# Loop-invariant index arithmetic and wait counts in the LSTM time loop, hoisted per group on the tensor, scalar and vector engines

A Trainium2 kernel in raw Bass, reviewed for correctness before it was run.

## The reference

~~~python
import numpy as np
import jax
import jax.numpy as jnp
def _softmax(x, axis=-1):
    return jax.nn.softmax(x, axis=axis)
def _gelu(x):
    return jax.nn.gelu(x, approximate=True)
def _silu(x):
    return jax.nn.silu(x)
def _sigmoid(x):
    return jax.nn.sigmoid(x)
def _layernorm(x, axis=-1, eps=1e-05):
    m = jnp.mean(x, axis=axis, keepdims=True)
    v = jnp.var(x, axis=axis, keepdims=True)
    return (x - m) / jnp.sqrt(v + eps)
def _scatter_add(tgt, idx, src, axis=0):
    return tgt.at[idx].add(src)
def _segment_sum(src, seg, n):
    return jax.ops.segment_sum(src, seg, n)
kernel_name = 'mk_cond_resid_d1_seqx_r2_7e819d'
def setup_inputs(seed: int=0):
    np.random.seed(seed)
    _w = jnp.asarray
    def _rec_inputs():
        import jax
        import jax.numpy as jnp
        _rk = jax.random.key(seed)
        x = -0.000125 + 0.9999 * jax.random.normal(jax.random.fold_in(_rk, 1), (8, 512, 512), jnp.float32)
        _lenS = 512 - jax.random.randint(jax.random.fold_in(_rk, 7), (8,), 0, max(1, 512 // 4) + 1, jnp.int32)
        _lenS2 = 512 - jax.random.randint(jax.random.fold_in(_rk, 8), (8,), 0, max(1, 512 // 4) + 1, jnp.int32)
        cond_1024 = -0.00493535 + 1.00056 * jax.random.normal(jax.random.fold_in(_rk, 11), (8, 512), jnp.float32)
        return (x, cond_1024)
    x, cond_1024 = _rec_inputs()
    def _L0_cond_setup():
        import jax, jax.numpy as jnp
        import numpy as np
        import math
        N, T, D, H = (64, 256, 512, 512)
        def lstm_forward(x, h0, Wx, Wh, b):
            Hd = h0.shape[1]
            xW = jnp.einsum('ntd,dg->ntg', x, Wx) + b
            c0 = jnp.zeros_like(h0)
            def step(carry, xw_t):
                prev_h, prev_c = carry
                a = xw_t + prev_h @ Wh
                i = jax.nn.sigmoid(a[:, :Hd])
                f = jax.nn.sigmoid(a[:, Hd:2 * Hd])
                o = jax.nn.sigmoid(a[:, 2 * Hd:3 * Hd])
                g = jnp.tanh(a[:, 3 * Hd:])
                next_c = f * prev_c + i * g
                next_h = o * jnp.tanh(next_c)
                return ((next_h, next_c), next_h)
            (_, _), hs = jax.lax.scan(step, (h0, c0), jnp.swapaxes(xW, 0, 1))
            return jnp.swapaxes(hs, 0, 1)
        key = jax.random.key(seed)
        k1, k2, k3, k4 = jax.random.split(key, 4)
        x = jax.random.normal(k1, (N, T, D), dtype=jnp.float32)
        h0 = jax.random.normal(k2, (N, H), dtype=jnp.float32)
        Wx = jax.random.normal(k3, (D, 4 * H), dtype=jnp.float32) / math.sqrt(D)
        Wh = jax.random.normal(k4, (H, 4 * H), dtype=jnp.float32) / math.sqrt(H)
        b = jnp.zeros((4 * H,), dtype=jnp.float32)
        return {'x': x, 'h0': h0, 'Wx': Wx, 'Wh': Wh, 'b': b}
    _L0_cond_all = _L0_cond_setup()
    _L0_cond_in = {k: v for k, v in _L0_cond_all.items() if k in ('Wx', 'Wh', 'b')}
    del _L0_cond_all
    return {'x': x, 'cond_1024': cond_1024, 'L0_cond_Wx': _L0_cond_in['Wx'], 'L0_cond_Wh': _L0_cond_in['Wh'], 'L0_cond_b': _L0_cond_in['b']}
def reference(x, cond_1024, L0_cond_Wx, L0_cond_Wh, L0_cond_b):
    import jax
    import jax.numpy as jnp
    def _L0_cond_ref(x, h0, Wx, Wh, b):
        import jax, jax.numpy as jnp
        import numpy as np
        import math
        N, T, D, H = (64, 256, 512, 512)
        def lstm_forward(x, h0, Wx, Wh, b):
            Hd = h0.shape[1]
            xW = jnp.einsum('ntd,dg->ntg', x, Wx) + b
            c0 = jnp.zeros_like(h0)
            def step(carry, xw_t):
                prev_h, prev_c = carry
                a = xw_t + prev_h @ Wh
                i = jax.nn.sigmoid(a[:, :Hd])
                f = jax.nn.sigmoid(a[:, Hd:2 * Hd])
                o = jax.nn.sigmoid(a[:, 2 * Hd:3 * Hd])
                g = jnp.tanh(a[:, 3 * Hd:])
                next_c = f * prev_c + i * g
                next_h = o * jnp.tanh(next_c)
                return ((next_h, next_c), next_h)
            (_, _), hs = jax.lax.scan(step, (h0, c0), jnp.swapaxes(xW, 0, 1))
            return jnp.swapaxes(hs, 0, 1)
        return lstm_forward(x, h0, Wx, Wh, b)
    x = x + _L0_cond_ref(x, cond_1024, L0_cond_Wx, L0_cond_Wh, L0_cond_b)
    return x
_drawn_inputs = setup_inputs
def setup_inputs(seed=0):
    import zlib
    import numpy as np
    out = dict(_drawn_inputs(seed))
    spreads = {'L0_cond_b': (0.0, 0.1)}
    factors = {}
    for name, (base, spread) in spreads.items():
        noise = np.random.default_rng([zlib.crc32(name.encode()), seed]).standard_normal(out[name].shape)
        drawn = base * np.exp(spread * noise) if base else spread * noise
        out[name] = jnp.asarray(drawn.astype(out[name].dtype))
    for name, factor in factors.items():
        out[name] = (out[name] * factor).astype(out[name].dtype)
    return out
~~~

## The kernel before

This version passed the check below.

~~~python
import concourse.bass as bass
from concourse import mybir
from contextlib import ExitStack
def lstm_residual_kernel(nc, x, h0, wx, wh, b, out):
    fp32, fp16, i32 = mybir.dt.float32, mybir.dt.float16, mybir.dt.int32
    ALU = mybir.AluOpType
    ACT = mybir.ActivationFunctionType
    AX = mybir.AxisListType
    ds = bass.ds
    P = 128
    N, T, D = x.shape
    H = wh.shape[0]
    K = H // P
    GATES = 4
    TILES = GATES * H // P
    CUTS = ((0, 1), (1, 3), (3, 4))
    CUT_TILE = (0, 4, 12)
    WIDTHS = tuple(e - f for f, e in CUTS)
    C = len(CUTS)
    ST = P // N
    BLOCKS = T // ST
    CHUNK_BLOCKS = 4
    CT = CHUNK_BLOCKS * ST
    CW = CT * N
    UNROLL = K
    GROUPS = ST // UNROLL
    RING = 2 * CT
    XRING = 16
    XT_RING = 2 * CHUNK_BLOCKS
    HRING = 2
    AHEAD = XT_RING
    PIECES = K
    FIRST_TILES = TILES + 1
    COLS = 2 * 2 * N
    assert K == 4 and GROUPS == PIECES and D == H and ST * N == P and CW == 512 and XRING * 2 == BLOCKS
    H_EXP, TOP_EXP, LEAST = 14, 14, 2.0 ** -60
    ONE_EXPONENT = 1 << 23
    BIAS = 127
    WH, WX, X, H0 = range(4)
    def cut_tiles(cut):
        return range(CUT_TILE[cut], CUT_TILE[cut] + GATES * WIDTHS[cut])
    def cut_raw(w, cut):
        return w.rearrange("p k (g c) -> p k g c", g=GATES)[:, :, :, CUTS[cut][0] * P:CUTS[cut][1] * P]
    def cut_columns(w, cut):
        tiles = cut_tiles(cut)
        return w[:, :, tiles[0] * P:(tiles[-1] + 1) * P].rearrange("p k (g c) -> p k g c", g=GATES)
    ctx = ExitStack()
    with ctx:
        def sb(name, shape, dt):
            return ctx.enter_context(nc.sbuf_tensor(name, shape, dt))
        def pb(name, shape, dt):
            return ctx.enter_context(nc.psum_tensor(name, shape, dt))
        def sem(name):
            return ctx.enter_context(nc.semaphore(name))
        wh_parts = sb("wh_parts", [P, 2, K, TILES * P], fp16)
        wh_hi, wh_lo = wh_parts[:, 0, :, :], wh_parts[:, 1, :, :]
        x_late = wh_parts[:, :, :, :].rearrange("p s k n -> p (s k n)").bitcast(fp32).rearrange("p (s d) -> p s d", d=D)
        wx_hi = sb("wx_hi", [P, K, TILES * P], fp16)
        wx_lo = sb("wx_lo", [P, K, TILES * P], fp16)
        proj = sb("proj", [P, RING, TILES, N], fp32)
        flat_proj = proj[:, :, :, :].rearrange("p t n b -> p (t n b)")
        wx_raw = flat_proj[:, 0:K * TILES * P].rearrange("p (k n) -> p k n", k=K)
        wh_raw = flat_proj[:, K * TILES * P:2 * K * TILES * P].rearrange("p (k n) -> p k n", k=K)
        x_rows = sb("x_rows", [P, XRING, D], fp32)
        x_scaled = sb("x_scaled", [P, D], fp32)
        x_parts = sb("x_parts", [P, 2, D], fp16)
        xt_hi = sb("xt_hi", [P, K, XT_RING * P], fp16)
        xt_lo = sb("xt_lo", [P, K, XT_RING * P], fp16)
        h_hist = sb("h_hist", [P, HRING, K, 2, N, ST], fp16)
        h_now = [sb(f"h_now{i}", [P, K, N], fp32) for i in range(2)]
        out_rows = sb("out_rows", [P, 2, D], fp32)
        h_parts = [sb(f"h_parts{i}", [P, K, 2, N], fp16) for i in range(2)]
        GC = [width * N for width in WIDTHS]
        gates = [sb(f"gates{v}", [P, (GATES + 1) * GC[v]], fp32) for v in range(C)]
        summed = [sb(f"summed{v}", [P, GATES * GC[v]], fp32) for v in range(C)]
        products = [sb(f"products{v}", [P, 2 * GC[v]], fp32) for v in range(C)]
        o_scaled = [sb(f"o_scaled{v}", [P, GC[v]], fp32) for v in range(C)]
        tanh_c = [sb(f"tanh_c{v}", [P, GC[v]], fp32) for v in range(C)]
        ident = sb("ident", [P, P], fp32)
        ident16 = sb("ident16", [P, P], fp16)
        ones = sb("ones", [P, P], fp32)
        b_rows = sb("b_rows", [TILES, P], fp32)
        b_scaled = sb("b_scaled", [P, TILES], fp32)
        h0_rows = sb("h0_rows", [N, H], fp32)
        h0_parts = sb("h0_parts", [P, K, 2, N], fp16)
        h0_sum = sb("h0_sum", [P, TILES, N], fp32)
        most = sb("most", [P, 4], fp32)
        most_parts = sb("most_parts", [P, 2 + 2 * K], fp32)
        top = sb("top", [4, 1], fp32)
        top_diag = sb("top_diag", [4, 4], fp32)
        power = sb("power", [P, 4], fp32)
        scale = sb("scale", [P, 4], fp32)
        half_scale = sb("half_scale", [P, 4], fp32)
        unit = sb("unit", [P, 1], fp32)
        bias_unit = sb("bias_unit", [P, 1], fp32)
        bias_unit_half = sb("bias_unit_half", [P, 1], fp32)
        proj_tmp = sb("proj_tmp", [P, 2], fp32)
        proj_unit = sb("proj_unit", [P, 1], fp32)
        h0_unit = sb("h0_unit", [P, 1], fp32)
        rec = [pb(f"rec{v}", [P, 512], fp32) for v in range(C)]
        p_proj = pb("p_proj", [P, CW], fp32)
        p_xt = pb("p_xt", [P, K * P], fp32)
        p_xt_low = pb("p_xt_low", [P, P], fp32)
        p_out = pb("p_out", [P, K * P], fp32)
        p_set = pb("p_set", [P, 512], fp32)
        def rec_parts(cut):
            return rec[cut][:, 0:GATES * WIDTHS[cut] * COLS].rearrange("p (n s b) -> p n s b", s=COLS // N, b=N)[:, :, 0:2, :]
        XT_BANKS = (p_xt, p_out)
        PROJ_BANKS = (p_proj, p_out)
        s_wx_in = [sem(f"wx_in{k}") for k in range(K)]
        s_wh_in = [sem(f"wh_in{k}") for k in range(K)]
        s_small_in = sem("small_in")
        s_x_late = sem("x_late")
        s_x_in = sem("x_in")
        s_consts = sem("consts")
        s_small_t = sem("small_t")
        s_most = sem("most_done")
        s_dve = sem("dve_setup")
        s_most_t = sem("most_t")
        s_top = sem("top_ready")
        s_power = sem("power_psum")
        s_scales = sem("scales_ready")
        s_wx_hi = sem("wx_hi_ready")
        s_wh_hi = sem("wh_hi_ready")
        s_wx_split = sem("wx_split")
        s_wh_split = sem("wh_split")
        s_h0_prod = sem("h0_prod")
        s_h0_added = sem("h0_added")
        s_bank_set = sem("bank_bits_set")
        s_x_scaled = sem("x_scaled")
        s_x_high = sem("x_high_part")
        s_x_parts = sem("x_parts_ready")
        s_xt_psum = sem("xt_psum")
        s_xt_hi = sem("xt_hi_ready")
        s_xt = sem("xt_lo_ready")
        s_proj_psum = sem("proj_psum")
        s_proj = sem("proj_ready")
        s_seeded = sem("seeded")
        s_rec = [sem(f"rec{v}") for v in range(C)]
        s_h = [sem(f"h{v}") for v in range(C)]
        s_summed = sem("summed_ready")
        s_gates = sem("gates_ready")
        s_products = sem("products_ready")
        s_cell = sem("cell_ready")
        s_tanh_c = sem("tanh_c_ready")
        s_h_made = sem("h_made")
        s_h_kept = sem("h_kept")
        s_out_psum = sem("out_psum")
        s_out_rows = sem("out_rows_ready")
        s_stored = sem("stored")
        PROJ, XT, OUT = 1, 2, 4
        xt_end = BLOCKS - AHEAD
        proj_end = BLOCKS - CHUNK_BLOCKS
        SEGMENTS = [(0, 1, PROJ | XT), (1, xt_end, PROJ | XT | OUT),
                    (xt_end, proj_end, PROJ | OUT), (proj_end, BLOCKS, OUT)]
        block = ctx.enter_context(nc.Block())
        @block.sync
        def _(sp):
            for k in range(K):
                sp.dma_start(wx_raw[:, k, :], wx[k * P:(k + 1) * P, :]).then_inc(s_wx_in[k], 16)
            sp.dma_start(b_rows[:, :], b.rearrange("(n c) -> n c", c=P)).then_inc(s_small_in, 16)
            sp.dma_start(h0_rows[:, :], h0).then_inc(s_small_in, 16)
            for n in range(N):
                sp.dma_start(x_late[n * ST:(n + 1) * ST, :, :],
                             x[n, XRING * ST:, :].rearrange("(s t) d -> t s d", t=ST)).then_inc(s_x_late, 16)
            for n in range(N):
                sp.dma_start(x_rows[n * ST:(n + 1) * ST, :, :],
                             x[n, 0:XRING * ST, :].rearrange("(s t) d -> t s d", t=ST)).then_inc(s_x_in, 16 * 6)
            for k in range(K):
                sp.dma_start(wh_raw[:, k, :], wh[k * P:(k + 1) * P, :]).then_inc(s_wh_in[k], 16)
            def store(blk):
                sp.wait_ge(s_out_rows, (blk + 1) * PIECES + 1)
                for n in range(N):
                    sp.dma_start(out[n, ds(blk * ST, ST), :],
                                 out_rows[n * ST:(n + 1) * ST, ds(blk % 2, 1), :].rearrange("p s d -> p (s d)")
                                 ).then_inc(s_stored, 16)
            with sp.Fori(0, XRING) as blk:
                store(blk)
                for n in range(N):
                    sp.dma_start(x_rows[n * ST:(n + 1) * ST, ds(blk % XRING, 1), :].rearrange("p s d -> p (s d)"),
                                 x[n, ds((blk + XRING) * ST, ST), :]).then_inc(s_x_in, 16)
            with sp.Fori(XRING, BLOCKS) as blk:
                store(blk)
            sp.wait_ge(s_stored, 16 * N * BLOCKS + 1)
        @block.gpsimd
        def _(pool):
            nc.gpsimd.memset(ident[:, :], 0.0).then_inc(s_consts, 1)
            pool.wait_ge(s_consts, 1)
            nc.gpsimd.affine_select(out=ident[:, :], in_=ident[:, :], compare_op=ALU.not_equal, fill=1.0,
                                    base=0, pattern=[[-1, P]], channel_multiplier=1).then_inc(s_consts, 1)
            nc.gpsimd.memset(ones[:, :], 1.0).then_inc(s_consts, 1)
            pool.wait_ge(s_consts, 3)
            nc.gpsimd.tensor_copy(ident16[:, :], ident[:, :]).then_inc(s_consts, 1)
            def split_x(blk):
                nc.gpsimd.tensor_tensor(x_scaled[:, :], x_rows[:, ds(blk % XRING, 1), :].rearrange("p s d -> p (s d)"),
                                        scale[:, X:X + 1].broadcast_to([P, D]), ALU.mult).then_inc(s_x_scaled, 1)
                pool.wait_ge(s_xt_psum, blk * PIECES)
                pool.wait_ge(s_x_scaled, blk - XT_RING + 1)
                nc.gpsimd.tensor_tensor(x_parts[:, 0, :], x_scaled[:, :], ones[:, 0:1].broadcast_to([P, D]), ALU.mult).then_inc(s_x_high, 1)
                pool.wait_ge(s_x_high, blk - XT_RING + 1)
                nc.gpsimd.tensor_tensor(x_parts[:, 1, :], x_scaled[:, :], x_parts[:, 0, :], ALU.subtract
                                        ).then_inc(s_x_parts, 1)
                pool.wait_ge(s_x_parts, blk - XT_RING + 1)
            pool.wait_ge(s_scales, 1)
            for cut in range(C):
                for g0, g1, by in ((0, 3, half_scale), (3, 4, scale)):
                    i = nc.gpsimd.tensor_scalar(cut_columns(wh_hi, cut)[:, :, g0:g1, :], cut_raw(wh_raw, cut)[:, :, g0:g1, :],
                                                by[:, WH:WH + 1], None, ALU.mult)
            i.then_inc(s_wh_hi, 1)
            with pool.Fori(XT_RING, XRING) as blk:
                split_x(blk)
            with pool.Fori(XRING, BLOCKS) as blk:
                pool.wait_ge(s_x_in, 16 * N * (blk - XRING + 7))
                split_x(blk)
        @block.tensor
        def _(pe):
            def transpose_x(bank, rows):
                for k in range(K):
                    t = nc.tensor.transpose(bank[:, k * P:(k + 1) * P], rows[:, k * P:(k + 1) * P], ident[:, :])
                t.then_inc(s_xt_psum, PIECES)
            def transpose_x_piece(blk, k):
                pe.wait_ge(s_x_parts, blk - XT_RING + 1)
                pe.wait_ge(s_xt_hi, blk * PIECES + k)
                pe.wait_ge(s_xt, blk * PIECES + k)
                for part, bank in enumerate((p_xt, p_xt_low)):
                    t = nc.tensor.matmul(bank[:, 0:P], x_parts[:, part, ds(k * P, P)], ident16[:, :], start=True, stop=True)
                t.then_inc(s_xt_psum, 1)
            def transpose_h(blk, k, to):
                for part in range(2):
                    rows = h_hist[:, ds(blk % HRING, 1), ds(k, 1), part, :, :].rearrange("p r k b t -> p (r k b t)")
                    t = nc.tensor.matmul(to, rows, ident16[:, :], start=(part == 0), stop=(part == 1))
                return t
            def project(tile, k, bank=p_proj):
                w_col = ds((tile % TILES) * P, P)
                x_col = ds(((tile // TILES) % 2) * CW, CW)
                for i, (w, xt) in enumerate(((wx_hi, xt_hi), (wx_hi, xt_lo), (wx_lo, xt_hi))):
                    m = nc.tensor.matmul(bank[:, :], w[:, k, w_col], xt[:, k, x_col],
                                         start=(k == 0 and i == 0), stop=(k == K - 1 and i == 2))
                if k == K - 1:
                    m.then_inc(s_proj_psum, 1)
            def recur(cut, of, parts, first=0, end=None):
                for i, n in list(enumerate(cut_tiles(cut)))[first:end]:
                    for k in range(*CUTS[of]):
                        for w in (wh_hi, wh_lo):
                            m = nc.tensor.matmul(rec[cut][:, i * COLS:(i + 1) * COLS], w[:, k, n * P:(n + 1) * P],
                                                 parts[:, k, :, :].rearrange("p s b -> p (s b)")
                                                 .unsqueeze(1).broadcast_to([P, COLS // (2 * N), 2 * N]),
                                                 start=False, stop=True, skip_group_check=True)
                return m
            pe.wait_ge(s_consts, 4)
            pe.wait_ge(s_small_in, 32)
            nc.tensor.transpose(p_set[:, 0:TILES], b_rows[:, :], ident[0:TILES, 0:TILES])
            for k in range(K):
                t = nc.tensor.transpose(p_set[:, TILES + k * N:TILES + (k + 1) * N],
                                        h0_rows[:, k * P:(k + 1) * P], ident[0:N, 0:N])
            t.then_inc(s_small_t, 1)
            for bank in rec:
                for n in range(2):
                    m = nc.tensor.matmul(bank[:, n * P:(n + 1) * P], ident[:, :], ident[:, :],
                                         start=(n == 0), stop=True, skip_group_check=True)
            m.then_inc(s_bank_set, 1)
            pe.wait_ge(s_most, 1)
            nc.tensor.transpose(p_out[0:4, 0:P], most[:, :], ident[:, :]).then_inc(s_most_t, 1)
            pe.wait_ge(s_top, 1)
            nc.tensor.matmul(p_out[:, P:P + 4], ones[0:4, :], top_diag[:, :], start=True, stop=True).then_inc(s_power, 1)
            pe.wait_ge(s_x_in, 16 * N * 6)
            for blk in range(XT_RING):
                pe.wait_ge(s_scales, 1) if blk < 2 else pe.wait_ge(s_xt, (blk - 1) * PIECES)
                transpose_x(XT_BANKS[blk % 2], x_rows[:, blk, :])
            def project_tile(tile, i):
                for k in range(K):
                    project(tile, k, PROJ_BANKS[i])
            pe.wait_ge(s_xt, XT_RING * PIECES)
            pe.wait_ge(s_wx_split, 1)
            for i in range(2):
                project_tile(i, i)
            for cut in range(C):
                tiles = cut_tiles(cut)
                pe.wait_ge(s_wx_split, cut + 1)
                with pe.Fori(max(tiles[0], 2) // 2, min(tiles[-1] + 1, TILES - 2) // 2) as pair:
                    for i in range(2):
                        pe.wait_ge(s_proj, pair * 2 + i - 1)
                        project_tile(pair * 2 + i, i)
            pe.wait_ge(s_wh_split, 1)
            for n in range(TILES):
                for k in range(K):
                    for i, w in enumerate((wh_hi, wh_lo)):
                        m = nc.tensor.matmul(p_set[:, n * 2 * N:(n + 1) * 2 * N], w[:, k, n * P:(n + 1) * P],
                                             h0_parts[:, k, :, :].rearrange("p s b -> p (s b)"),
                                             start=(k == 0 and i == 0), stop=(k == K - 1 and i == 1))
            m.then_inc(s_h0_prod, 1)
            for tile in range(TILES - 2, TILES + 1):
                pe.wait_ge(s_proj, tile - 1)
                project_tile(tile, tile % 2)
            pe.wait_ge(s_seeded, 1)
            for first, end, parts in SEGMENTS:
                with pe.Fori(first, end) as blk:
                    with pe.Fori(0, GROUPS) as group:
                        step0 = pe.snap(blk * ST + group * UNROLL)
                        for u in range(UNROLL):
                            h_in = h_parts[(u + 1) % 2]
                            pe.wait_ge(s_h[0], step0 + u + 1)
                            recur(0, 0, h_in)
                            pe.wait_ge(s_seeded, step0 + u + 1)
                            recur(1, 0, h_in)
                            pe.wait_ge(s_h[1], step0 + u + 1)
                            recur(0, 1, h_in)
                            recur(1, 1, h_in, 0, K)
                            pe.wait_ge(s_h[2], step0 + u + 1)
                            recur(0, 2, h_in).then_inc(s_rec[0], 1)
                            recur(1, 1, h_in, K, 2 * K)
                            recur(1, 2, h_in).then_inc(s_rec[1], 1)
                            for of in range(C):
                                m = recur(2, of, h_in)
                            m.then_inc(s_rec[2], 1)
                            if parts & PROJ:
                                tile = blk * GROUPS + group + FIRST_TILES
                                if parts & XT:
                                    needed = tile // TILES * TILES + (CHUNK_BLOCKS - 1) * PIECES + u + 1
                                else:
                                    needed = BLOCKS * PIECES
                                pe.wait_ge(s_xt_hi, needed)
                                pe.wait_ge(s_xt, needed)
                                if u == 0:
                                    pe.wait_ge(s_proj, tile)
                                project(tile, u)
                            if u == 0 and parts & XT:
                                transpose_x_piece(blk + AHEAD, group)
                            if u == 1 and parts & OUT:
                                pe.wait_ge(s_h_kept, blk * ST)
                                pe.wait_ge(s_out_rows, (blk - 1) * PIECES + group + 1)
                                transpose_h(blk - 1, group, p_out[:, 0:P]).then_inc(s_out_psum, 1)
            pe.wait_ge(s_h_kept, T)
            pe.wait_ge(s_out_rows, (BLOCKS - 1) * PIECES + 1)
            for k in range(PIECES):
                t = transpose_h(BLOCKS - 1, k, p_out[:, k * P:(k + 1) * P])
            t.then_inc(s_out_psum, 1)
        @block.scalar
        def _(act):
            def high_parts(cut):
                for g0, g1, by in ((0, 3, half_scale), (3, 4, scale)):
                    a = nc.scalar.activation(cut_columns(wx_hi, cut)[:, :, g0:g1, :], cut_raw(wx_raw, cut)[:, :, g0:g1, :],
                                             ACT.Copy, scale=by[:, WX:WX + 1])
                a.then_inc(s_wx_hi, 1)
            def x_high(blk, bank=p_xt):
                act.wait_ge(s_xt_psum, (blk + 1) * PIECES)
                nc.scalar.activation(xt_hi[:, :, ds((blk % XT_RING) * P, P)],
                                     bank[:, :].rearrange("p (k c) -> p k c", k=K),
                                     ACT.Copy, scale=scale[:, X:X + 1]).then_inc(s_xt_hi, PIECES)
            def keep_projection(tile, bank=p_proj):
                act.wait_ge(s_proj_psum, tile + 1)
                to = proj[:, ds(((tile // TILES) % 2) * CT, CT), ds(tile % TILES, 1), :]
                nc.scalar.activation(to.rearrange("p (q t) n b -> p q t (n b)", t=ST),
                                     bank[:, :].rearrange("p (q b t) -> p q t b", b=N, t=ST),
                                     ACT.Identity, scale=proj_unit[:, 0:1],
                                     bias=b_scaled[:, ds(tile % TILES, 1)]).then_inc(s_proj, 1)
            def seed(cut, step):
                tiles = cut_tiles(cut)
                return nc.scalar.activation(
                    rec_parts(cut), proj[:, ds(step % RING, 1), tiles[0]:tiles[-1] + 1, :].rearrange("p t n b -> p (t n) b")
                    .unsqueeze(2).broadcast_to([P, len(tiles), 2, N]), ACT.Copy)
            act.wait_ge(s_scales, 1)
            for blk in range(XT_RING):
                x_high(blk, XT_BANKS[blk % 2])
            for cut in range(C):
                high_parts(cut)
            act.wait_ge(s_wx_split, C)
            with act.Fori(0, TILES // 2) as pair:
                for i in range(2):
                    keep_projection(pair * 2 + i, PROJ_BANKS[i])
            act.wait_ge(s_wh_split, 1)
            keep_projection(TILES, PROJ_BANKS[0])
            act.wait_ge(s_bank_set, 1)
            act.wait_ge(s_h0_added, 1)
            seed(0, 0)
            seed(2, 0)
            seed(1, 0).then_inc(s_seeded, 1)
            unit_reg = act.alloc_register("unit")
            act.reg_load(unit_reg, unit[0:1, 0:1].bitcast(i32))
            def tanh_gates(cut, turn):
                act.wait_ge(s_summed, turn)
                nc.scalar.activation(gates[cut][:, 0:GATES * GC[cut]], summed[cut][:, :], ACT.Tanh,
                                     scale=unit_reg).then_inc(s_gates, 1)
            def tanh_cell(cut, turn):
                act.wait_ge(s_cell, turn)
                nc.scalar.activation(tanh_c[cut][:, :], gates[cut][:, GATES * GC[cut]:], ACT.Tanh,
                                     scale=0.5).then_inc(s_tanh_c, 1)
            def keep_h(blk, t, u):
                act.wait_ge(s_h[C - 1], blk * ST + t + 2)
                nc.scalar.activation(h_hist[:, ds(blk % HRING, 1), :, :, :, ds(t, 1)].rearrange("p r k s b t -> p (r k s b t)"),
                                     h_parts[u % 2][:, :, :, :].rearrange("p k s b -> p (k s b)"), ACT.Copy).then_inc(s_h_kept, 1)
            def keep_x_piece(blk, k):
                act.wait_ge(s_xt_psum, blk * PIECES + k + 1)
                nc.scalar.activation(xt_hi[:, ds(k, 1), ds((blk % XT_RING) * P, P)].rearrange("p k c -> p (k c)"),
                                     p_xt[:, 0:P], ACT.Copy).then_inc(s_xt_hi, 1)
            for first, end, parts in SEGMENTS:
                with act.Fori(first, end) as blk:
                    with act.Fori(0, GROUPS) as group:
                        step0 = act.snap(blk * ST + group * UNROLL)
                        for u in range(UNROLL):
                            step = step0 + u
                            turns = [step * C + cut + 1 for cut in range(C)]
                            tanh_gates(0, turns[0])
                            if u == UNROLL - 1 and parts & PROJ:
                                act.wait_ge(s_proj, ((step0 + UNROLL) // CT + 1) * TILES)
                            seed(0, step + 1)
                            tanh_cell(0, turns[0])
                            tanh_gates(1, turns[1])
                            seed(1, step + 1).then_inc(s_seeded, 1)
                            tanh_cell(1, turns[1])
                            tanh_gates(2, turns[2])
                            seed(2, step + 1)
                            tanh_cell(2, turns[2])
                            if u == 0 and parts & XT:
                                keep_x_piece(blk + AHEAD, group)
                            if u == UNROLL - 1 and parts & PROJ:
                                keep_projection(blk * GROUPS + group + FIRST_TILES)
                            keep_h(blk, group * UNROLL + u, u)
        @block.vector
        def _(dve):
            chained = [0]
            def chain(instruction):
                chained[0] += 1
                instruction.then_inc(s_dve, 1)
                dve.wait_ge(s_dve, chained[0])
            def low_parts(raw, hi, lo, which, cut):
                for g in range(GATES):
                    by = scale if g == GATES - 1 else half_scale
                    i = nc.vector.scalar_tensor_tensor(cut_columns(lo, cut)[:, :, g, :], cut_raw(raw, cut)[:, :, g, :],
                                                       by[:, which:which + 1], cut_columns(hi, cut)[:, :, g, :],
                                                       ALU.mult, ALU.subtract)
                return i
            def x_low(blk, bank=p_xt):
                dve.wait_ge(s_xt_hi, (blk + 1) * PIECES)
                nc.vector.scalar_tensor_tensor(xt_lo[:, :, ds((blk % XT_RING) * P, P)],
                                               bank[:, :].rearrange("p (k c) -> p k c", k=K), scale[:, X:X + 1],
                                               xt_hi[:, :, ds((blk % XT_RING) * P, P)],
                                               ALU.mult, ALU.subtract).then_inc(s_xt, PIECES)
            def keep_x_piece(blk, k):
                dve.wait_ge(s_xt_psum, blk * PIECES + k + 1)
                nc.vector.tensor_copy(xt_lo[:, ds(k, 1), ds((blk % XT_RING) * P, P)].rearrange("p k c -> p (k c)"),
                                      p_xt_low[:, :]).then_inc(s_xt, 1)
            def add_x(blk, columns, h):
                return nc.vector.scalar_tensor_tensor(out_rows[:, ds(blk % 2, 1), columns].rearrange("p s d -> p (s d)"), h,
                                                      2.0 ** -H_EXP,
                                                      x_rows[:, ds(blk % XRING, 1), columns].rearrange("p s d -> p (s d)"),
                                                      ALU.mult, ALU.add)
            for cut in range(C):
                i = nc.vector.memset(gates[cut][:, GATES * GC[cut]:], 0.0)
                if cut < 2:
                    i.then_inc((s_stored, s_out_rows)[cut], 1)
            for cut in range(C):
                nc.vector.memset(h_parts[1][:, CUTS[cut][0]:CUTS[cut][1], :, :], 0.0).then_inc(s_h[cut], 1)
            def most_of(to, of, axis):
                return nc.vector.tensor_reduce(to, of, axis=axis, op=ALU.max, apply_absolute_value=True)
            for k in range(K):
                dve.wait_ge(s_wx_in[k], 16)
                most_of(most_parts[:, 2 + k:3 + k], wx_raw[:, k, :], AX.X)
            dve.wait_ge(s_small_t, 1)
            most_of(most[:, H0:H0 + 1], p_set[:, TILES:TILES + K * N], AX.X)
            dve.wait_ge(s_x_late, 16 * N)
            most_of(most_parts[:, 1:2], x_late, AX.XY)
            dve.wait_ge(s_x_in, 16 * N * 6)
            most_of(most_parts[:, 0:1], x_rows[:, :, :], AX.XY)
            for k in range(K):
                dve.wait_ge(s_wh_in[k], 16)
                i = most_of(most_parts[:, 2 + K + k:3 + K + k], wh_raw[:, k, :], AX.X)
            chain(i)
            for which, lo, hi in ((X, 0, 2), (WX, 2, 2 + K), (WH, 2 + K, 2 + 2 * K)):
                i = nc.vector.tensor_reduce(most[:, which:which + 1], most_parts[:, lo:hi], axis=AX.X, op=ALU.max)
            i.then_inc(s_most, 1)
            dve.wait_ge(s_most_t, 1)
            chain(nc.vector.tensor_reduce(top[:, :], p_out[0:4, 0:P], axis=AX.X, op=ALU.max))
            chain(nc.vector.tensor_scalar(top[:, :], top[:, :], LEAST, None, ALU.max))
            chain(nc.vector.tensor_scalar(top[:, :].bitcast(i32), top[:, :].bitcast(i32), (255 << 23), None, ALU.bitwise_and))
            nc.vector.tensor_scalar(top_diag[:, :], ident[0:4, 0:4], top[:, 0:1], None, ALU.mult).then_inc(s_top, 1)
            dve.wait_ge(s_power, 1)
            chain(nc.vector.tensor_copy(power[:, :], p_out[:, P:P + 4]))
            chain(nc.vector.tensor_scalar(scale[:, :].bitcast(i32), power[:, :].bitcast(i32), -1.0,
                                          float((2 * BIAS + TOP_EXP) * ONE_EXPONENT), ALU.mult, ALU.add))
            nc.vector.tensor_scalar(half_scale[:, :], scale[:, :], 0.5, None, ALU.mult)
            nc.vector.tensor_scalar(unit[:, :], power[:, WH:WH + 1], 2.0 ** -(TOP_EXP + H_EXP), None, ALU.mult)
            chain(nc.vector.tensor_scalar(bias_unit[:, :], scale[:, WH:WH + 1], 2.0 ** (H_EXP - 1), None, ALU.mult))
            nc.vector.tensor_scalar(bias_unit_half[:, :], bias_unit[:, :], 0.5, None, ALU.mult)
            nc.vector.tensor_scalar(h0_unit[:, :], power[:, H0:H0 + 1], 2.0 ** (H_EXP - 1 - TOP_EXP), None, ALU.mult)
            chain(nc.vector.tensor_scalar(proj_tmp[:, 0:1], bias_unit[:, :], 2.0 ** (-2 * TOP_EXP), None, ALU.mult))
            chain(nc.vector.tensor_tensor(proj_tmp[:, 1:2], proj_tmp[:, 0:1], power[:, X:X + 1], ALU.mult))
            chain(nc.vector.tensor_tensor(proj_unit[:, :], proj_tmp[:, 1:2], power[:, WX:WX + 1], ALU.mult))
            for cut, (first, end) in enumerate(CUTS):
                b_t = p_set[:, 0:TILES].rearrange("p (g s) -> p g s", g=GATES)[:, :, first:end]
                tiles = cut_tiles(cut)
                to = b_scaled[:, tiles[0]:tiles[-1] + 1].rearrange("p (g s) -> p g s", g=GATES)
                nc.vector.tensor_scalar(to[:, 0:3, :], b_t[:, 0:3, :], bias_unit_half[:, 0:1], None, ALU.mult)
                nc.vector.tensor_scalar(to[:, 3:4, :], b_t[:, 3:4, :], bias_unit[:, 0:1], None, ALU.mult)
            h0_t = p_set[:, TILES:TILES + K * N].rearrange("p (k b) -> p k b", k=K)
            chain(nc.vector.tensor_scalar(h0_parts[:, :, 0, :], h0_t, scale[:, H0:H0 + 1], None, ALU.mult))
            nc.vector.scalar_tensor_tensor(h0_parts[:, :, 1, :], h0_t, scale[:, H0:H0 + 1], h0_parts[:, :, 0, :],
                                           ALU.mult, ALU.subtract)
            nc.vector.tensor_copy(proj_tmp[:, 0:1], proj_tmp[:, 1:2]).then_inc(s_scales, 1)
            for blk in range(XT_RING):
                x_low(blk, XT_BANKS[blk % 2])
            for cut in range(C):
                dve.wait_ge(s_wx_hi, cut + 1)
                low_parts(wx_raw, wx_hi, wx_lo, WX, cut).then_inc(s_wx_split, 1)
            dve.wait_ge(s_wh_hi, 1)
            for cut in range(C):
                i = low_parts(wh_raw, wh_hi, wh_lo, WH, cut)
            i.then_inc(s_wh_split, 1)
            dve.wait_ge(s_h0_prod, 1)
            chain(nc.vector.tensor_reduce(h0_sum[:, :, :], p_set[:, 0:TILES * 2 * N].rearrange("p (n s b) -> p n b s", s=2, b=N),
                                          axis=AX.X, op=ALU.add))
            dve.wait_ge(s_proj, TILES)
            nc.vector.scalar_tensor_tensor(proj[:, 0, :, :], h0_sum[:, :, :], h0_unit[:, 0:1], proj[:, 0, :, :],
                                           ALU.mult, ALU.add).then_inc(s_h0_added, 1)
            def sum_gates(cut, step):
                dve.wait_ge(s_rec[cut], step + 1)
                nc.vector.tensor_reduce(summed[cut][:, :].rearrange("p (n b) -> p n b", b=N),
                                        rec_parts(cut).rearrange("p n s b -> p n b s"),
                                        axis=AX.X, op=ALU.add).then_inc(s_summed, 1)
            def cell_products(cut, turn):
                gate, c = gates[cut], GC[cut]
                dve.wait_ge(s_gates, turn)
                nc.vector.scalar_tensor_tensor(products[cut][:, :], gate[:, 0:2 * c], 1.0, gate[:, 3 * c:5 * c],
                                               ALU.add, ALU.mult).then_inc(s_products, 1)
            def scale_o(cut):
                nc.vector.tensor_scalar(o_scaled[cut][:, :], gates[cut][:, 2 * GC[cut]:3 * GC[cut]], 1.0, 2.0 ** (H_EXP - 1),
                                        ALU.add, ALU.mult)
            def new_cell(cut, turn):
                c = GC[cut]
                dve.wait_ge(s_products, turn)
                nc.vector.scalar_tensor_tensor(gates[cut][:, 4 * c:5 * c], products[cut][:, c:2 * c], 0.5,
                                               products[cut][:, 0:c], ALU.mult, ALU.add).then_inc(s_cell, 1)
            def h_views(cut, u):
                slices = slice(*CUTS[cut])
                return h_now[u % 2][:, slices, :], h_parts[u % 2][:, slices, 0, :], h_parts[u % 2][:, slices, 1, :]
            def new_h(cut, u, turn):
                whole, high, low = h_views(cut, u)
                o3 = o_scaled[cut][:, :].rearrange("p (s b) -> p s b", b=N)
                tanh3 = tanh_c[cut][:, :].rearrange("p (s b) -> p s b", b=N)
                dve.wait_ge(s_tanh_c, turn)
                nc.vector.tensor_tensor(high, o3, tanh3, ALU.mult)
                nc.vector.tensor_tensor(whole, o3, tanh3, ALU.mult).then_inc(s_h_made, 1)
            def split_h(cut, u, turn):
                whole, high, low = h_views(cut, u)
                dve.wait_ge(s_h_made, turn)
                nc.vector.tensor_tensor(low, whole, high, ALU.subtract).then_inc(s_h[cut], 1)
            for first, end, parts in SEGMENTS:
                with dve.Fori(first, end) as blk:
                    with dve.Fori(0, GROUPS) as group:
                        step0 = dve.snap(blk * ST + group * UNROLL)
                        for u in range(UNROLL):
                            step = step0 + u
                            turns = [step * C + cut + 1 for cut in range(C)]
                            sum_gates(0, step)
                            cell_products(0, turns[0])
                            scale_o(0)
                            new_cell(0, turns[0])
                            sum_gates(1, step)
                            new_h(0, u, turns[0])
                            cell_products(1, turns[1])
                            split_h(0, u, turns[0])
                            scale_o(1)
                            new_cell(1, turns[1])
                            sum_gates(2, step)
                            new_h(1, u, turns[1])
                            cell_products(2, turns[2])
                            scale_o(2)
                            split_h(1, u, turns[1])
                            new_cell(2, turns[2])
                            new_h(2, u, turns[2])
                            split_h(2, u, turns[2])
                            if u == 0 and parts & XT:
                                keep_x_piece(blk + AHEAD, group)
                            if u == 1 and parts & OUT:
                                dve.wait_ge(s_out_psum, (blk - 1) * PIECES + group + 1)
                                dve.wait_ge(s_stored, 16 * N * (blk - 1) + 1)
                                add_x(blk - 1, ds(group * P, P), p_out[:, 0:P]).then_inc(s_out_rows, 1)
            dve.wait_ge(s_out_psum, (BLOCKS - 1) * PIECES + 1)
            dve.wait_ge(s_stored, 16 * N * (BLOCKS - 1) + 1)
            add_x(BLOCKS - 1, slice(0, D), p_out[:, :]).then_inc(s_out_rows, PIECES)
_INS = ["x", "cond_1024", "L0_cond_Wx", "L0_cond_Wh", "L0_cond_b"]
_OUTS = [((8, 512, 512), "float32")]
def kernel(**inputs):
    import numpy as _np
    import concourse.bacc as _bacc
    from concourse import mybir as _mybir
    from concourse.bass_utils import run_bass_kernel_spmd as _run
    nc = _bacc.Bacc("TRN2", target_bir_lowering=False, num_devices=1)
    arrays, args = {}, []
    for name in _INS:
        a = _np.ascontiguousarray(inputs[name])
        arrays[f"in_{name}_dram"] = a
        args.append(nc.dram_tensor(f"in_{name}_dram", a.shape, _mybir.dt.from_np(a.dtype), kind="ExternalInput").ap())
    for i, (shape, dtype) in enumerate(_OUTS):
        dt = _mybir.dt.from_np(_np.dtype(dtype))
        args.append(nc.dram_tensor(f"out_{i}_dram", shape, dt, kind="ExternalOutput").ap())
    lstm_residual_kernel(nc, *args)
    r = _run(nc, [arrays], core_ids=[0])
    got = tuple(r.results[0][f"out_{i}_dram"] for i in range(len(_OUTS)))
    return got[0]
~~~

## The change

The change cuts the sequencer work between steps of the recurrence. Turn numbers, tile numbers and buffer offsets are computed once per group of four steps with `snap`, and buffers such as `xt_hi`, `out_rows` and `x_rows` are addressed through one flat offset instead of several dynamic indices. The tensor engine's per-step waits on `s_xt_hi` and `s_xt` before each projection piece are folded into one wait at `u == 0` and one at `u == UNROLL - 1`, expressed by the turn number. Order and results are meant to stay the same.

~~~diff
--- before.py
+++ after.py
@@ -217,25 +217,20 @@
             def transpose_x(bank, rows):
                 for k in range(K):
                     t = nc.tensor.transpose(bank[:, k * P:(k + 1) * P], rows[:, k * P:(k + 1) * P], ident[:, :])
                 t.then_inc(s_xt_psum, PIECES)
-            def transpose_x_piece(blk, k):
-                pe.wait_ge(s_x_parts, blk - XT_RING + 1)
-                pe.wait_ge(s_xt_hi, blk * PIECES + k)
-                pe.wait_ge(s_xt, blk * PIECES + k)
+            def transpose_x_piece(at):
                 for part, bank in enumerate((p_xt, p_xt_low)):
-                    t = nc.tensor.matmul(bank[:, 0:P], x_parts[:, part, ds(k * P, P)], ident16[:, :], start=True, stop=True)
+                    t = nc.tensor.matmul(bank[:, 0:P], x_parts[:, part, ds(at, P)], ident16[:, :], start=True, stop=True)
                 t.then_inc(s_xt_psum, 1)
             def transpose_h(blk, k, to):
                 for part in range(2):
                     rows = h_hist[:, ds(blk % HRING, 1), ds(k, 1), part, :, :].rearrange("p r k b t -> p (r k b t)")
                     t = nc.tensor.matmul(to, rows, ident16[:, :], start=(part == 0), stop=(part == 1))
                 return t
-            def project(tile, k, bank=p_proj):
-                w_col = ds((tile % TILES) * P, P)
-                x_col = ds(((tile // TILES) % 2) * CW, CW)
+            def project(w_at, x_at, k, bank=p_proj):
                 for i, (w, xt) in enumerate(((wx_hi, xt_hi), (wx_hi, xt_lo), (wx_lo, xt_hi))):
-                    m = nc.tensor.matmul(bank[:, :], w[:, k, w_col], xt[:, k, x_col],
+                    m = nc.tensor.matmul(bank[:, :], w[:, k, ds(w_at, P)], xt[:, k, ds(x_at, CW)],
                                          start=(k == 0 and i == 0), stop=(k == K - 1 and i == 2))
                 if k == K - 1:
                     m.then_inc(s_proj_psum, 1)
             def recur(cut, of, parts, first=0, end=None):
@@ -268,9 +263,9 @@
                 pe.wait_ge(s_scales, 1) if blk < 2 else pe.wait_ge(s_xt, (blk - 1) * PIECES)
                 transpose_x(XT_BANKS[blk % 2], x_rows[:, blk, :])
             def project_tile(tile, i):
                 for k in range(K):
-                    project(tile, k, PROJ_BANKS[i])
+                    project((tile % TILES) * P, ((tile // TILES) % 2) * CW, k, PROJ_BANKS[i])
             pe.wait_ge(s_xt, XT_RING * PIECES)
             pe.wait_ge(s_wx_split, 1)
             for i in range(2):
                 project_tile(i, i)
@@ -295,41 +290,50 @@
             pe.wait_ge(s_seeded, 1)
             for first, end, parts in SEGMENTS:
                 with pe.Fori(first, end) as blk:
                     with pe.Fori(0, GROUPS) as group:
-                        step0 = pe.snap(blk * ST + group * UNROLL)
+                        turn = pe.snap(blk * GROUPS + group)
+                        step0 = pe.snap(turn * UNROLL)
+                        if parts & PROJ:
+                            tile = pe.snap(turn + FIRST_TILES)
+                            w_at = pe.snap((tile % TILES) * P)
+                            x_at = pe.snap(((tile // TILES) % 2) * CW)
                         for u in range(UNROLL):
                             h_in = h_parts[(u + 1) % 2]
-                            pe.wait_ge(s_h[0], step0 + u + 1)
+                            steps = pe.snap(step0 + (u + 1))
+                            pe.wait_ge(s_h[0], steps)
                             recur(0, 0, h_in)
-                            pe.wait_ge(s_seeded, step0 + u + 1)
+                            pe.wait_ge(s_seeded, steps)
                             recur(1, 0, h_in)
-                            pe.wait_ge(s_h[1], step0 + u + 1)
+                            pe.wait_ge(s_h[1], steps)
                             recur(0, 1, h_in)
                             recur(1, 1, h_in, 0, K)
-                            pe.wait_ge(s_h[2], step0 + u + 1)
+                            pe.wait_ge(s_h[2], steps)
                             recur(0, 2, h_in).then_inc(s_rec[0], 1)
                             recur(1, 1, h_in, K, 2 * K)
                             recur(1, 2, h_in).then_inc(s_rec[1], 1)
                             for of in range(C):
                                 m = recur(2, of, h_in)
                             m.then_inc(s_rec[2], 1)
+                            if u == 0 and parts & XT:
+                                pe.wait_ge(s_xt_hi, turn + AHEAD * PIECES)
+                                pe.wait_ge(s_xt, turn + AHEAD * PIECES)
+                            if u == UNROLL - 1 and parts & XT:
+                                pe.wait_ge(s_xt_hi, turn + (AHEAD * PIECES + 1))
+                                pe.wait_ge(s_xt, turn + (AHEAD * PIECES + 1))
+                            if u == 0 and parts & PROJ and not parts & XT:
+                                pe.wait_ge(s_xt_hi, BLOCKS * PIECES)
+                                pe.wait_ge(s_xt, BLOCKS * PIECES)
                             if parts & PROJ:
-                                tile = blk * GROUPS + group + FIRST_TILES
-                                if parts & XT:
-                                    needed = tile // TILES * TILES + (CHUNK_BLOCKS - 1) * PIECES + u + 1
-                                else:
-                                    needed = BLOCKS * PIECES
-                                pe.wait_ge(s_xt_hi, needed)
-                                pe.wait_ge(s_xt, needed)
                                 if u == 0:
                                     pe.wait_ge(s_proj, tile)
-                                project(tile, u)
+                                project(w_at, x_at, u)
                             if u == 0 and parts & XT:
-                                transpose_x_piece(blk + AHEAD, group)
+                                pe.wait_ge(s_x_parts, blk + (AHEAD - XT_RING + 1))
+                                transpose_x_piece(group * P)
                             if u == 1 and parts & OUT:
                                 pe.wait_ge(s_h_kept, blk * ST)
-                                pe.wait_ge(s_out_rows, (blk - 1) * PIECES + group + 1)
+                                pe.wait_ge(s_out_rows, turn - (PIECES - 1))
                                 transpose_h(blk - 1, group, p_out[:, 0:P]).then_inc(s_out_psum, 1)
             pe.wait_ge(s_h_kept, T)
             pe.wait_ge(s_out_rows, (BLOCKS - 1) * PIECES + 1)
             for k in range(PIECES):
@@ -346,15 +350,16 @@
                 act.wait_ge(s_xt_psum, (blk + 1) * PIECES)
                 nc.scalar.activation(xt_hi[:, :, ds((blk % XT_RING) * P, P)],
                                      bank[:, :].rearrange("p (k c) -> p k c", k=K),
                                      ACT.Copy, scale=scale[:, X:X + 1]).then_inc(s_xt_hi, PIECES)
-            def keep_projection(tile, bank=p_proj):
+            def keep_projection(tile, bank=p_proj, to=None):
                 act.wait_ge(s_proj_psum, tile + 1)
-                to = proj[:, ds(((tile // TILES) % 2) * CT, CT), ds(tile % TILES, 1), :]
+                step, n = to or (((tile // TILES) % 2) * CT, tile % TILES)
+                to = proj[:, ds(step, CT), ds(n, 1), :]
                 nc.scalar.activation(to.rearrange("p (q t) n b -> p q t (n b)", t=ST),
                                      bank[:, :].rearrange("p (q b t) -> p q t b", b=N, t=ST),
                                      ACT.Identity, scale=proj_unit[:, 0:1],
-                                     bias=b_scaled[:, ds(tile % TILES, 1)]).then_inc(s_proj, 1)
+                                     bias=b_scaled[:, ds(n, 1)]).then_inc(s_proj, 1)
             def seed(cut, step):
                 tiles = cut_tiles(cut)
                 return nc.scalar.activation(
                     rec_parts(cut), proj[:, ds(step % RING, 1), tiles[0]:tiles[-1] + 1, :].rearrange("p t n b -> p (t n) b")
@@ -388,16 +393,20 @@
             def keep_h(blk, t, u):
                 act.wait_ge(s_h[C - 1], blk * ST + t + 2)
                 nc.scalar.activation(h_hist[:, ds(blk % HRING, 1), :, :, :, ds(t, 1)].rearrange("p r k s b t -> p (r k s b t)"),
                                      h_parts[u % 2][:, :, :, :].rearrange("p k s b -> p (k s b)"), ACT.Copy).then_inc(s_h_kept, 1)
-            def keep_x_piece(blk, k):
-                act.wait_ge(s_xt_psum, blk * PIECES + k + 1)
-                nc.scalar.activation(xt_hi[:, ds(k, 1), ds((blk % XT_RING) * P, P)].rearrange("p k c -> p (k c)"),
+            def keep_x_piece(turn, at):
+                act.wait_ge(s_xt_psum, turn + 1)
+                nc.scalar.activation(xt_hi[:, :, :].rearrange("p k c -> p (k c)")[:, ds(at, P)],
                                      p_xt[:, 0:P], ACT.Copy).then_inc(s_xt_hi, 1)
             for first, end, parts in SEGMENTS:
                 with act.Fori(first, end) as blk:
                     with act.Fori(0, GROUPS) as group:
-                        step0 = act.snap(blk * ST + group * UNROLL)
+                        group_turn = act.snap(blk * GROUPS + group)
+                        step0 = act.snap(group_turn * UNROLL)
+                        x_at = act.snap(group * (XT_RING * P) + (blk % XT_RING) * P)
+                        tile = act.snap(group_turn + FIRST_TILES)
+                        tile_at = (act.snap(((tile // TILES) % 2) * CT), act.snap(tile % TILES))
                         for u in range(UNROLL):
                             step = step0 + u
                             turns = [step * C + cut + 1 for cut in range(C)]
                             tanh_gates(0, turns[0])
@@ -411,11 +420,11 @@
                             tanh_gates(2, turns[2])
                             seed(2, step + 1)
                             tanh_cell(2, turns[2])
                             if u == 0 and parts & XT:
-                                keep_x_piece(blk + AHEAD, group)
+                                keep_x_piece(group_turn + AHEAD * PIECES, x_at)
                             if u == UNROLL - 1 and parts & PROJ:
-                                keep_projection(blk * GROUPS + group + FIRST_TILES)
+                                keep_projection(tile, p_proj, tile_at)
                             keep_h(blk, group * UNROLL + u, u)
         @block.vector
         def _(dve):
             chained = [0]
@@ -435,17 +444,18 @@
                 nc.vector.scalar_tensor_tensor(xt_lo[:, :, ds((blk % XT_RING) * P, P)],
                                                bank[:, :].rearrange("p (k c) -> p k c", k=K), scale[:, X:X + 1],
                                                xt_hi[:, :, ds((blk % XT_RING) * P, P)],
                                                ALU.mult, ALU.subtract).then_inc(s_xt, PIECES)
-            def keep_x_piece(blk, k):
-                dve.wait_ge(s_xt_psum, blk * PIECES + k + 1)
-                nc.vector.tensor_copy(xt_lo[:, ds(k, 1), ds((blk % XT_RING) * P, P)].rearrange("p k c -> p (k c)"),
+            def keep_x_piece(turn, at):
+                dve.wait_ge(s_xt_psum, turn + 1)
+                nc.vector.tensor_copy(xt_lo[:, :, :].rearrange("p k c -> p (k c)")[:, ds(at, P)],
                                       p_xt_low[:, :]).then_inc(s_xt, 1)
-            def add_x(blk, columns, h):
-                return nc.vector.scalar_tensor_tensor(out_rows[:, ds(blk % 2, 1), columns].rearrange("p s d -> p (s d)"), h,
+            def add_x(out_at, x_at, h):
+                width = h.shape[1]
+                return nc.vector.scalar_tensor_tensor(out_rows[:, :, :].rearrange("p s d -> p (s d)")[:, ds(out_at, width)], h,
                                                       2.0 ** -H_EXP,
-                                                      x_rows[:, ds(blk % XRING, 1), columns].rearrange("p s d -> p (s d)"),
-                                                      ALU.mult, ALU.add)
+                                                      x_rows[:, :, :].rearrange("p s d -> p (s d)")[:, ds(x_at, width)],
+                                                      ALU.mult, ALU.add).then_inc(s_out_rows, width // P)
             for cut in range(C):
                 i = nc.vector.memset(gates[cut][:, GATES * GC[cut]:], 0.0)
                 if cut < 2:
                     i.then_inc((s_stored, s_out_rows)[cut], 1)
@@ -546,9 +556,14 @@
                 nc.vector.tensor_tensor(low, whole, high, ALU.subtract).then_inc(s_h[cut], 1)
             for first, end, parts in SEGMENTS:
                 with dve.Fori(first, end) as blk:
                     with dve.Fori(0, GROUPS) as group:
-                        step0 = dve.snap(blk * ST + group * UNROLL)
+                        group_turn = dve.snap(blk * GROUPS + group)
+                        step0 = dve.snap(group_turn * UNROLL)
+                        xt_at = dve.snap(group * (XT_RING * P) + (blk % XT_RING) * P)
+                        if parts & OUT:
+                            out_at = dve.snap(((blk - 1) % 2) * D + group * P)
+                            x_at = dve.snap(((blk - 1) % XRING) * D + group * P)
                         for u in range(UNROLL):
                             step = step0 + u
                             turns = [step * C + cut + 1 for cut in range(C)]
                             sum_gates(0, step)
@@ -569,16 +584,16 @@
                             new_cell(2, turns[2])
                             new_h(2, u, turns[2])
                             split_h(2, u, turns[2])
                             if u == 0 and parts & XT:
-                                keep_x_piece(blk + AHEAD, group)
+                                keep_x_piece(group_turn + AHEAD * PIECES, xt_at)
                             if u == 1 and parts & OUT:
-                                dve.wait_ge(s_out_psum, (blk - 1) * PIECES + group + 1)
+                                dve.wait_ge(s_out_psum, group_turn - (PIECES - 1))
                                 dve.wait_ge(s_stored, 16 * N * (blk - 1) + 1)
-                                add_x(blk - 1, ds(group * P, P), p_out[:, 0:P]).then_inc(s_out_rows, 1)
+                                add_x(out_at, x_at, p_out[:, 0:P])
             dve.wait_ge(s_out_psum, (BLOCKS - 1) * PIECES + 1)
             dve.wait_ge(s_stored, 16 * N * (BLOCKS - 1) + 1)
-            add_x(BLOCKS - 1, slice(0, D), p_out[:, :]).then_inc(s_out_rows, PIECES)
+            add_x((BLOCKS - 1) % 2 * D, (BLOCKS - 1) % XRING * D, p_out[:, :])
 _INS = ["x", "cond_1024", "L0_cond_Wx", "L0_cond_Wh", "L0_cond_b"]
 _OUTS = [((8, 512, 512), "float32")]
 def kernel(**inputs):
     import numpy as _np
~~~

## The check

The check is the build for the chip, then a run in the instruction-level simulator with its race detector on. The run must end, and the outputs must be finite and agree with the reference within bounds. The ways it can end:

A. it passes
B. a data race: two accesses to the same memory (SBUF, PSUM or DRAM) that nothing orders, a PSUM bank conflict among them
C. a semaphore race: a wait that different increments can meet, or an increment or clear that is not ordered with a wait and can change what the wait sees
D. deadlock or hang: instructions wait on each other for ever, whether the build finds the cycle, the simulator stops, or the run times out
E. NaN or inf turns up in an output or on the way
F. wrong values: finite, but they differ from the reference by more than the check allows
G. a read of memory that was never written or still holds another tile's data, or an access out of bounds
H. the build refuses the kernel: no space, an operand or instruction that the hardware rules do not allow, or a check of the builder such as low-precision accumulation
I. the chip stops the program with an error

## The review, before the run

Constants: ST=16, BLOCKS=32, GROUPS=PIECES=UNROLL=4, TILES=16, AHEAD=XT_RING=8, FIRST_TILES=17. The segments are blocks 0, 1–23, 24–27 and 28–31, and `turn = 4*blk + group`.

**Folded waits on `s_xt_hi` / `s_xt` (highest risk).** ACT writes `xt_hi`, DVE writes `xt_lo`, and `project` reads both. The old wait for piece u was `tile // TILES * TILES + 12 + u + 1`, with tile = turn+17. Write turn = 16c + r.
- For r from 0 to 14, the old need is 16c+29+u, at most 16c+32. The new wait at `u == 0` is turn+32 = 16c+r+32, which covers every u.
- For r = 15 the tile enters the next chunk, so the need is 16c+45+u. The `u == 0` wait gives 16c+47, which covers u=0,1,2. Piece u=3 needs 16c+48, exactly turn+33, and the added wait at `u == UNROLL - 1` supplies it.
- Turn 95 is the last XT turn. It has r=15 and waits for 128, the full count.
- Blocks 24–27 wait for `BLOCKS * PIECES` = 128 at u=0 of each turn, as before.

The first turn waits for 32, which setup provides as 8 blocks × 4.

**Deadlock.** The turn+32 wait now stands before `project` at u=0. The piece it needs was kept during u=0 of the previous turn. The turn+33 wait at u=3 needs the piece transposed at u=0 of this turn. ACT and DVE keep that piece before their u=1 work, which the tensor engine's u=2 and u=3 steps already depend on. No cycle.

**Reuse of `p_xt` / `p_xt_low`.** The old `transpose_x_piece` waited for (blk+8)*4+group = turn+32. The same wait still precedes the transpose.

**Reuse of the `xt` ring.** Slot blk%8 last held chunk blk//4, whose last tile is projected at turn 16*(blk//4)−2. The chain of tensor-engine order, `s_xt_psum`, then the writer still orders the overwrite.

**Other rewritten counts.** `s_x_parts` is blk+1 in both versions. `s_out_rows` and `s_out_psum` become turn−3, equal to (blk−1)*4+group+1. `s_xt_psum` becomes turn+33, as before. `s_proj` still waits for `tile`, which protects the single `p_proj` bank.

**Flat offsets.**
- `xt`: group*1024 + (blk%8)*128, at most 3968, plus 128 = 4096 columns. (blk+8)%8 equals blk%8.
- `out_rows`: at most 512+384+128 = 1024.
- `x_rows`: at most 7680+384+128 = 8192.
- `proj`: step 0 or 64 with length 64, in a ring of 128.
- The final `add_x` uses offsets 512 and 7680 with width 512.

**Increments in `add_x`.** `width // P` is 1 inside the loop and 4 at the tail. The external `then_inc` calls were removed at both sites, so nothing is counted twice and the last store still gets 32*4+1.

**Extra tile.** Tile 128 at turn 111 is still projected from stale chunk data into ring step 0. By then ACT has seeded step 448 from the other half, and the tile never reaches an output, as before.

**Python.** `to or (...)` tests a non-empty tuple, so it takes the given offsets. `not parts & XT` groups correctly. Names assigned only under `PROJ` or `OUT` are used only under those flags.

**Numerics.** Operands, matmul order and accumulation flags are unchanged, and so are the dtypes.

**Least trusted.** Snapped registers now feed `ds(...)` directly, as in `ds(w_at, P)`, `ds(step, CT)` and `ds(out_at, width)`. Earlier, a snapped value reached a slice only through `% RING`, which bounds it by itself. If the builder forgot the range on `snap`, a bounds check could refuse the kernel. The extra live registers per engine are a lesser worry: about nine snapped values on the tensor engine, four of them short-lived. Snapped values already passed through `+`, `//` and `%` in the old code, and the actual addresses are all in range.

Chances: A 0.87, B 0.03, C 0.01, D 0.02, E 0.005, F 0.015, G 0.01, H 0.035, I 0.005.

Forecast: A.

## The result

The version passed the check.

## Which parts matter

Each of these was run through the same check:

- the change without its part at lines 272 to 309 (from `project(tile, k, PROJ_BANKS[i])`) of the kernel before: was refused by the build ("ValueError: Slice must be None, int, slice, DynSlice, or RuntimeValue /   line 215, in lstm_residual_kernel: @block.tensor /   line 271, in _: project_tile(i, i)")
- the change without its part at lines 439 to 580 (from `def keep_x_piece(blk, k):`) of the kernel before: passed the check

## Why

The version passed. Its riskiest parts are places where old and new counts or addresses must agree, and the code settles each by arithmetic.

**Folded waits on `s_xt_hi` and `s_xt`.** `project` reads `xt_hi` (written by ACT) and `xt_lo` (written by DVE). The old count for piece u was `tile // TILES * TILES + (CHUNK_BLOCKS - 1) * PIECES + u + 1`. Take turn = 16c + r, so tile = 16c + r + 17.
- For r from 0 to 14 the old count is 16c + 29 + u, at most 16c + 32. The new wait `turn + AHEAD * PIECES` is 16c + r + 32, enough for all four pieces.
- For r = 15 the tile falls in the next chunk and the old count is 16c + 45 + u. The first wait gives 16c + 47, exactly what u = 2 needs. Piece u = 3 needs 16c + 48, which is the second wait, `turn + (AHEAD * PIECES + 1)`.

At r = 15 there is no slack. A first wait one smaller would no longer name the piece read at u = 2. Without the second wait, the u = 3 read would be ordered indirectly, through other waits such as those on `s_h`. Neither slip was run.

**No cycle.** In the tensor stream, `transpose_x_piece(group * P)` stands at u = 0 and the wait for turn + 33 at u = 3. ACT and DVE place `keep_x_piece` at the end of u = 0, before their work for u = 1. The tensor engine's step u = 2 already waits, through `s_h`, for that u = 1 work. So when it reaches the later wait, the engines that satisfy it are past the copy.

**`p_xt` and `p_xt_low`.** `transpose_x_piece` lost its own waits. The `u == 0 and parts & XT` wait stands earlier in the same step with the same value: (blk + 8) * 4 + group = turn + 32. Every earlier piece has therefore been copied out before the banks are overwritten.

**Output counts.** `turn - (PIECES - 1)` equals (blk - 1) * 4 + group + 1, as before. `add_x` now increments `s_out_rows` itself by `width // P`: 1 in the loop and 4 at the tail. With the memset's 1 and 31 * 4 from the loop the count stands at 125, and the tail brings it to 129, the last `store`'s wait. A fixed increment of 1 would stop at 126, and the sync engine would wait for ever (not run).

**Flat offsets.** `group * (XT_RING * P) + (blk % XT_RING) * P` uses 1024, the true stride of k in `xt_hi`. Its last slice ends at 4096. A stride of `D` there would have put pieces in wrong columns (not run).

**What the two partial runs say.** Leaving out lines 272 to 309 was refused at `project_tile(i, i)`. The old call `project(tile, k, PROJ_BANKS[i])` then met the new signature, so the bank landed in the place of `k`. That shows the call and the definition must change together; it says nothing about the folded waits.

Leaving out lines 439 to 580 put the old vector code beside the new tensor and scalar code, and it passed. The vector rewrite is therefore not needed for correctness, and the new counts on the other two engines agree with the old ones on DVE.

No run isolates the folded waits, and none shows whether the kernel became faster.

## On a chip

No chip run is shown. In the code, the changed lines keep the operands and flags of the engine instructions and alter how addresses and wait values are computed and how many waits the tensor engine makes, so any gain in sequencer time stays open. The reuse of the `xt` slots also relies on matmuls completing in program order, which the Trainium skill's page "TensorE: Matmul & The Clock Gate" states.

## The review in hindsight

The forecast was right. The deciding step was splitting turn = 16c + r and treating r = 15 apart. That is where the tile crosses into the next chunk, and it explains why the change has two waits: "Piece u=3 needs 16c+48, exactly turn+33". Checking only a typical turn would have made the second wait look redundant, and the zero margin at u = 2 would have gone unseen.

The review also placed the stricter wait against the position of `keep_x_piece` on ACT and DVE, which rules out a hang at that wait, and followed the increment that moved into `add_x` to the last store.

It trusted least the snapped values that feed `ds(...)` directly. The code could not settle what the builder does with their range; the passing build did. No real flaw stands out.

## What to carry to other kernels

When several waits are folded into one, compare old and new counts for every residue of the loop index, above all where a division or modulo steps to the next chunk. When a wait moves out of a helper, check that the same value still stands before each access it guarded, including reuse of a PSUM bank. When an increment moves into a helper, add up the total to the last wait, tail call included. When a helper's signature changes, check every call against it: here an old call to `project` left in place was refused by the build, while the setup calls of `keep_projection` could stay because its new argument has a default.
